# A change to a kernel

A Trainium2 kernel in Tile for eight cores. Each change is traced through the code before it is run; then its result is given, and at the end why.

## The inputs

From the reference program:

~~~python
kernel_name = 'mk_recurrent_d2_jaxref_r8_f7e1cc'
~~~

The reference program's inputs, by name, type and shape, before any split over the cores:

~~~text
L0_attn_x: bfloat16 [4, 256, 256]
L0_attn_Wq: bfloat16 [256, 256]
L0_attn_Wk: bfloat16 [256, 256]
L0_attn_Wv: bfloat16 [256, 256]
L0_attn_Wo: bfloat16 [256, 256]
L0_ffn_router_weight: bfloat16 [16, 256]
L0_ffn_router_bias: bfloat16 [16]
L0_ffn_gate_up_proj: bfloat16 [16, 256, 512]
L0_ffn_gate_up_proj_bias: bfloat16 [16, 512]
L0_ffn_down_proj: bfloat16 [16, 256, 256]
L0_ffn_down_proj_bias: bfloat16 [16, 256]
L1_attn_Wqk: bfloat16 [256, 256]
L1_attn_bqk: bfloat16 [256]
L1_attn_Wv: bfloat16 [256, 256]
L1_attn_bv: bfloat16 [256]
L1_attn_Wu: bfloat16 [256, 256]
L1_attn_bu: bfloat16 [256]
L1_attn_Wo: bfloat16 [256, 256]
L1_attn_bo: bfloat16 [256]
L1_attn_ln_g: bfloat16 [256]
L1_attn_ln_b: bfloat16 [256]
L1_ffn_router_w: bfloat16 [256, 32]
L1_ffn_w_gate: bfloat16 [32, 256, 96]
L1_ffn_w_up: bfloat16 [32, 256, 96]
L1_ffn_w_down: bfloat16 [32, 96, 256]
L1_ffn_ws_gate: bfloat16 [256, 512]
L1_ffn_ws_up: bfloat16 [256, 512]
L1_ffn_ws_down: bfloat16 [512, 256]
~~~

## The kernel

This version passes the check below. Parts that the changes do not touch are left out, as marked.

~~~python
import numpy as np
import ml_dtypes
from concourse import mybir
import concourse.bass as bass
AF = mybir.ActivationFunctionType
AL = mybir.AluOpType
AX = mybir.AxisListType
ET = mybir.EngineType
BF = mybir.dt.bfloat16
F16 = mybir.dt.float16
F32 = mybir.dt.float32
NEG = -1.0e30
SILU_CAP = 11.914 / (1.0 + np.exp(-11.914))
def input_shard_spec():
    return {
        "L0_attn_x": (("core_a", "core_b"), None, None),
        "L0_ffn_gate_up_proj": ("hbm", None, None),
        "L0_ffn_gate_up_proj_bias": ("hbm", None),
        "L0_ffn_down_proj": ("hbm", None, None),
    }
def _tables():
    bf = ml_dtypes.bfloat16
    ident = np.eye(128)
    blk = (np.arange(128)[:, None] // 16 == np.arange(128)[None, :] // 16)
    t16 = np.concatenate([ident, blk], 1).astype(np.float16)
    swap = np.zeros((128, 128))
    e = np.arange(128)
    swap[(e // 16) * 16 + (e % 16 + 8) % 16, e] = 1.0
    ip = np.concatenate([ident, swap], 1).astype(bf)
# ... lines 30 to 42 stand in the diff
        q = 2 * np.arange(64) + p
        m = np.where(key[None, 0:128] <= q[:, None], 0.0, NEG)
        msk[p, 0:64, 0:128] = m
        msk[p, 64:128, 0:128] = m
# ... lines 47 to 66 stand in the diff
    pair = (pid // 2) * 2
    mate = pair + rap
    with (
        tc.sbuf_pool(name="sb", bufs=1) as sb,
        tc.sbuf_pool(name="wk", bufs=3) as wk,
        tc.psum_pool(name="ps", bufs=1) as pp,
    ):
# ... lines 74 to 82 stand in the diff
            return sb.tile(shape, dt, name=name)
        oth_all = st([128, 8, 256], BF, "oth_all")
# ... lines 85 to 131 stand in the diff
        xo = st([128, 256], BF, "xo")
        SP.dma_start(out=xo[:], in_=ins["L0_attn_x"][0, bass.ds(par, 128, step=2), :])
        wqk1 = wsq("L1_attn_Wqk")
        wvu1 = st([128, 2, 512], BF, "wvu1")
        SP.dma_start(out=wvu1[:, :, 0:256], in_=ins["L1_attn_Wv"][:, :].rearrange("(c p) d -> p c d", p=128))
        SP.dma_start(out=wvu1[:, :, 256:512], in_=ins["L1_attn_Wu"][:, :].rearrange("(c p) d -> p c d", p=128))
        brow = st([1, 1024], BF, "brow")
        for i, n in enumerate(["L1_attn_bqk", "L1_attn_bv", "L1_attn_bu", "L1_attn_bo"]):
            SP.dma_start(out=brow[:, 256 * i:256 * i + 256], in_=ins[n][:].unsqueeze(0))
        wr1 = st([128, 2, 32], BF, "wr1")
        SP.dma_start(out=wr1[:], in_=ins["L1_ffn_router_w"][:, :].rearrange("(c p) d -> p c d", p=128))
        wg1 = st([128, 16, 4, 96], BF, "wg1")
        wu1 = st([128, 16, 4, 96], BF, "wu1")
        wd1 = st([128, 24, 256], BF, "wd1")
        wgr = ins["L1_ffn_w_gate"][:, :, :].rearrange("(k u) (p c) i -> (u p) k (c i)", u=2, c=4)
        wur = ins["L1_ffn_w_up"][:, :, :].rearrange("(k u) (p c) i -> (u p) k (c i)", u=2, c=4)
        wdr = ins["L1_ffn_w_down"][:, :, :].rearrange("e i h -> (e i) h").rearrange("(f p) h -> p f h", p=128)
        wsg = st([128, 2, 512], BF, "wsg")
# ... lines 150 to 169 stand in the diff
        G.memset(wrm[:], 0.0)
        onesb = st([1, 128], BF, "onesb")
        G.memset(onesb[:], 1.0)
        vv = st([128, 2, 16, 17], F16, "vv")
        G.memset(vv[:, :, :, 16:17], 1.0)
# ... lines 175 to 177 left out
        ):
            sems = list(cc.sems)
            AG = dict(repeat="R p f -> S p R f")
            def xchg(i, out, in_):
                inc = cc.remote_dma_broadcast_einops(out, in_, remote_sem=sems[i], **AG)
# ... lines 183 to 213 stand in the diff
                                op0=AL.subtract, op1=AL.mult)
            pt = pM(F16)
            ptv = pt[:, 0:512].rearrange("p (c k) -> p c k", c=2)
            for t in range(2):
                for c in range(2):
# ... lines 219 to 235 stand in the diff
                    V.max(out=t8[:, t], in_=lg[:, t])
                nm = st([128, nt], F32, name + "nm")
                V.tensor_scalar(out=nm[:], in0=t8[:, :, 0], scalar1=-1.0, scalar2=None, op0=AL.mult)
                ex = st([128, nt, n], F32, name + "ex")
                for t in range(nt):
                    S.activation(out=ex[:, t], in_=lg[:, t], func=AF.Exp, bias=nm[:, t:t + 1])
                return t8, ex
            def router_b(lg, t8, ex, n, nt, name):
                me = st([128, nt, n], F32, name + "me")
                sm = st([128, nt], F32, name + "sm")
                for t in range(nt):
                    V.scalar_tensor_tensor(out=me[:, t], in0=lg[:, t], scalar=t8[:, t, 3:4], in1=ex[:, t], op0=AL.is_ge,
                                           op1=AL.mult, accum_out=sm[:, t:t + 1])
                rc = st([128, nt], F32, name + "rc")
                V.reciprocal(rc[:], sm[:])
                o = st([128, nt, n], F16, name + "o")
                for t in range(nt):
                    V.tensor_scalar(out=o[:, t], in0=me[:, t], scalar1=rc[:, t:t + 1], scalar2=None, op0=AL.mult)
                return o
            lg = pM()
            lgv = lg[:, 0:32].rearrange("p (t e) -> p t e", t=2)
            for t in range(2):
# ... lines 258 to 315 stand in the diff
                    for f in range(2):
                        for c in range(2):
                            T.matmul(dst[:, 256 * f:256 * f + 256],
# ... lines 319 to 329 stand in the diff
                    if on_act:
# ... lines 331 to 336 stand in the diff
                V.tensor_scalar(out=gm[:], in0=gl[:], scalar1=float(SILU_CAP), scalar2=None, op0=AL.min)
                h = wk.tile([128, 512], F16, name="h")
                V.tensor_tensor(out=h[:], in0=u2[:], in1=gm[:], op=AL.mult)
                hs = st([128, 2, 256], F16, f"hs{e}")
                (G if pool_mul else V).tensor_tensor(out=hs[:], in0=h[:].rearrange("p (f t) -> p f t", f=2),
                                                     in1=scb[:, e:e + 1].broadcast_to([128, 2, 256]), op=AL.mult)
                hss[e] = hs
            def moe_down(e):
                for o in (1, 0):
# ... lines 346 to 475 stand in the diff
            px = pM(F16)
            for c in range(2):
                T.transpose(px[:, 128 * c:128 * c + 128], xn1[:, 128 * c:128 * c + 128], id16)
            mine1 = st([128, 2, 128], F16, "mine1")
            V.tensor_copy(mine1[:].rearrange("p c q -> p (c q)"), px[:, 0:256])
            px4 = pM(F16)
            xn4 = xn1[:].rearrange("t (p c) -> t c p", c=4)
            for c in range(4):
# ... lines 484 to 499 stand in the diff
            eq = st([128, 256], F32, "eq")
            S.activation(out=eq[:], in_=pq[:, 0:256], func=AF.Exp)
            t81, ex1 = router_a(lg1v, 32, 1, "r1")
            eq2 = st([128, 256], F32, "eq2")
            V.tensor_scalar(out=eq2[:], in0=eq[:], scalar1=1.0, scalar2=-1.0, op0=AL.min, op1=AL.add)
            qk = st([128, 256], BF, "qk")
            V.scalar_tensor_tensor(out=qk[:], in0=pq[:, 0:256], scalar=0.0, in1=eq2[:], op0=AL.max, op1=AL.add)
            cmb = router_b(lg1v, t81, ex1, 32, 1, "r1")[:, 0]
            hw = st([128, 32, 96], BF, "hw")
            hT = st([128, 24, 128], BF, "hT")
            z1 = pZ()
            def m1_gu(q):
                t = {}
                for w, nm in ((wg1, "g"), (wu1, "u")):
                    a, b = pM(), pM()
                    for c in range(4):
                        for u, dst in ((0, a), (1, b)):
                            T.matmul(dst[:, 0:384].rearrange("p (k i) -> p k i", i=96), x4[64 * u:64 * u + 64, c],
                                     w[64 * u:64 * u + 64, 4 * q:4 * q + 4, c], start=(c == 0), stop=(c == 3))
# ... lines 519 to 582 stand in the diff
                             start=(i == 0), stop=(i == 1))
            gu_ = st([128, 256], BF, "gu_")
            V.tensor_tensor(out=gu_[:], in0=vu[:, 256:512], in1=lng[:], op=AL.mult)
# ... lines 586 to 611 stand in the diff
            V.tensor_tensor(out=y1[:], in0=g1[:], in1=ps1[:, 0:256], op=AL.mult)
            ob = st([128, 256], BF, "ob")
            V.tensor_tensor(out=ob[:], in0=y1[:], in1=x1[:], op=AL.add)
# ... lines 615 to 617 left out
            SP.dma_start(out=ov[:, 0:2], in_=fv[:, 0:2])
            S.dma_start(out=ov[:, 2:4], in_=fv[:, 2:4])
~~~

## The check

Each version is built for the chip and then run in the instruction-level simulator with its race detector on. The run must end, and the outputs must be finite and agree with the reference within bounds. A version can fail by a data race, a semaphore race, a deadlock, NaN or inf, wrong values, a read of memory that it has not written, or a refusal by the build. The simulator fills memory that was never written with NaN and refuses most reads of bytes that still belong to an earlier tile. Tile gives a tile its slot at its first write; tiles of one tag take their slots in the order in which the code first writes them, while other ready work may be reordered; a deadlock over slots is found when the kernel is built.

## Change 1, to the kernel above

~~~diff
--- before.py
+++ after.py
@@ -30,13 +30,13 @@
     i = np.arange(128) % 8
     sign = np.where((np.arange(128) % 16) // 8 == 0, -1.0, 1.0)
     inv = 1.0 / 10000.0 ** (i / 8.0)
-    colm = (np.arange(128)[:, None] // 16 == np.arange(8)[None, :]).astype(np.float64)
-    csf = np.zeros((128, 520), np.float32)
-    key = np.array([128 * s + 2 * k + u for s in range(2) for u in range(2) for k in range(64)])
+    colm = (np.arange(128)[:, None] // 16 % 2 == np.arange(2)[None, :]).astype(np.float64)
+    csf = np.zeros((128, 514), np.float32)
+    key = np.arange(256)
     ang = inv[:, None] * key[None, :]
     csf[:, 0:256] = np.cos(ang)
     csf[:, 256:512] = np.sin(ang) * sign[:, None]
-    csf[:, 512:520] = colm
+    csf[:, 512:514] = colm
     msk = np.zeros((2, 128, 192))
     sele = np.zeros((2, 16, 8, 128), np.float16)
     for p in range(2):
@@ -47,20 +47,21 @@
         msk[p, :, 128:192] = m.T
         for k in range(8):
             sele[p, 8 * p + k, k, :] = 1.0
-    sel16 = np.zeros((16, 16, 128))
-    for j in range(16):
-        sel16[j, j, :] = -1.0
-    return t16, ip, csf, msk.astype(bf), sele, sel16.astype(bf)
+    selm = np.zeros((128, 4, 128))
+    for g in range(4):
+        for j in range(4):
+            selm[32 * g + j, j, :] = -1.0
+    return t16, ip, csf, msk.astype(bf), sele, selm.astype(bf)
 def kernel(tc, ins, outs):
     nc = tc.nc
     V, S, G, T, SP = nc.vector, nc.scalar, nc.gpsimd, nc.tensor, nc.sync
-    t16_n, ip_n, csf_n, msk_n, sele_n, sel16_n = _tables()
+    t16_n, ip_n, csf_n, msk_n, sele_n, selm_n = _tables()
     t16_d = nc.inline_tensor(t16_n, name="t16")
     ip_d = nc.inline_tensor(ip_n, name="ip")
     csf_d = nc.inline_tensor(csf_n, name="csf")
     msk_d = nc.inline_tensor(msk_n, name="msk")
     sele_d = nc.inline_tensor(sele_n, name="sele")
-    sel16_d = nc.inline_tensor(sel16_n, name="sel16")
+    selm_d = nc.inline_tensor(selm_n, name="selm")
     pid = nc.partition_id()
     par = pid % 2
     rap = (pid + 1) % 2
@@ -74,9 +75,7 @@
         def ps(tag, bufs, dt):
             return pp.tile([128, 512 if dt == F32 else 1024], dt, tag=tag, bufs=bufs, name="p" + tag)
         def pM(dt=F32):
-            return ps("M", 4, dt)
-        def pT(dt=F32):
-            return ps("T", 3, dt)
+            return ps("M", 7, dt)
         def pZ(dt=F32):
             return ps("Z", 1, dt)
         def st(shape, dt, name):
@@ -85,47 +84,50 @@
         kv_all = st([128, 8, 256], BF, "kv_all")
         fin = st([128, 8, 256], BF, "fin")
         xt = st([128, 2, 256], BF, "xt")
-        xr = ins["L0_attn_x"][0].rearrange("(s i o) d -> o i s d", s=2, o=2)
-        SP.dma_start(out=xt[0:64], in_=xr[0])
-        S.dma_start(out=xt[64:128], in_=xr[1])
+        SP.dma_start(out=xt[:], in_=ins["L0_attn_x"][0].rearrange("(s p) d -> p s d", p=128))
         ip = st([128, 256], BF, "ip")
-        SP.dma_start(out=ip[:], in_=ip_d[:, :])
+        S.dma_start(out=ip[:], in_=ip_d[:, :])
         idb = ip[:, 0:128]
-        t16 = st([128, 256], F16, "t16")
-        S.dma_start(out=t16[:], in_=t16_d[:, :])
-        id16 = t16[:, 0:128]
-        blk = t16[:, 128:256]
         def wsq(name, eng=SP):
             t = st([128, 2, 256], BF, "w_" + name)
             eng.dma_start(out=t[:], in_=ins[name][:, :].rearrange("(c p) d -> p c d", p=128))
             return t
         wk_ = wsq("L0_attn_Wk")
+        t16 = st([128, 256], F16, "t16")
+        S.dma_start(out=t16[:], in_=t16_d[:, :])
+        id16 = t16[:, 0:128]
+        blk = t16[:, 128:256]
         wq_ = wsq("L0_attn_Wq")
         wr = st([16, 256], BF, "wr")
-        SP.dma_start(out=wr[:], in_=ins["L0_ffn_router_weight"][:, :])
+        S.dma_start(out=wr[:], in_=ins["L0_ffn_router_weight"][:, :])
+        gub = st([8, 512], BF, "gub")
+        S.dma_start(out=gub[:], in_=ins["L0_ffn_gate_up_proj_bias"][:, :])
         rb = st([1, 16], BF, "rb")
         SP.dma_start(out=rb[:], in_=ins["L0_ffn_router_bias"][:].unsqueeze(0))
-        csf = st([128, 520], F32, "csf")
-        SP.dma_start(out=csf[:], in_=csf_d[:, :])
-        gub = st([128, 8, 2, 2], BF, "gub")
-        gubr = ins["L0_ffn_gate_up_proj_bias"][:, :].rearrange("e (f p g) -> p e f g", p=128, g=2)
-        for f in range(2):
-            SP.dma_start(out=gub[:, :, f], in_=gubr[:, :, f])
         wgu = st([128, 8, 2, 512], BF, "wgu")
         wd = st([128, 8, 2, 256], BF, "wd")
-        def ld_e(e):
+        def ld_g(e):
             SP.dma_start(out=wgu[:, e], in_=ins["L0_ffn_gate_up_proj"][e].rearrange("(c p) f -> p c f", p=128))
+        def ld_d(e):
             SP.dma_start(out=wd[:, e], in_=ins["L0_ffn_down_proj"][e].rearrange("(f p) h -> p f h", p=128))
-        ld_e(0)
+        csf = st([128, 514], F32, "csf")
+        SP.dma_start(out=csf[:], in_=csf_d[:, :])
+        ld_g(0)
         wv_ = wsq("L0_attn_Wv")
         sele = st([16, 8, 128], F16, "sele")
         SP.dma_start(out=sele[:], in_=sele_d[bass.ds(par, 1), :, :, :].rearrange("a p e f -> p (a e) f"))
+        ld_g(1)
         msk = st([128, 192], BF, "msk")
         SP.dma_start(out=msk[:], in_=msk_d[bass.ds(par, 1), :, :].rearrange("a p f -> p (a f)"))
-        sel16 = st([16, 16, 128], BF, "sel16")
-        SP.dma_start(out=sel16[:], in_=sel16_d[:, :, :])
-        for e in range(1, 8):
-            ld_e(e)
+        selm = st([128, 4, 128], BF, "selm")
+        SP.dma_start(out=selm[:], in_=selm_d[:, :, :])
+        ld_d(0)
+        ld_g(2)
+        ld_d(1)
+        for e in range(3, 8):
+            ld_g(e)
+            ld_d(e - 1)
+        ld_d(7)
         wo_ = wsq("L0_attn_Wo")
         db = st([16, 256], BF, "db")
         SP.dma_start(out=db[:], in_=ins["L0_ffn_down_proj_bias"][:, :])
@@ -150,20 +152,14 @@
         wsu = st([128, 2, 512], BF, "wsu")
         lng = st([128, 256], BF, "lng")
         lnb = st([128, 256], BF, "lnb")
-        for q in range(4):
+        def ld_q(q):
             ks = slice(4 * q, 4 * q + 4)
             SP.dma_start(out=wg1[:, ks].rearrange("p k c i -> p k (c i)"), in_=wgr[:, ks])
             SP.dma_start(out=wu1[:, ks].rearrange("p k c i -> p k (c i)"), in_=wur[:, ks])
-            if q == 0:
-                SP.dma_start(out=lng[:], in_=ins["L1_attn_ln_g"][:].unsqueeze(0).broadcast_to([128, 256]))
-                SP.dma_start(out=lnb[:], in_=ins["L1_attn_ln_b"][:].unsqueeze(0).broadcast_to([128, 256]))
             SP.dma_start(out=wd1[:, 6 * q:6 * q + 6], in_=wdr[:, 6 * q:6 * q + 6])
-            if q == 1:
-                SP.dma_start(out=wsg[:], in_=ins["L1_ffn_ws_gate"][:, :].rearrange("(c p) d -> p c d", p=128))
-                SP.dma_start(out=wsu[:], in_=ins["L1_ffn_ws_up"][:, :].rearrange("(c p) d -> p c d", p=128))
-        wo1 = wsq("L1_attn_Wo")
-        wsd = st([128, 4, 256], BF, "wsd")
-        SP.dma_start(out=wsd[:], in_=ins["L1_ffn_ws_down"][:, :].rearrange("(c p) d -> p c d", p=128))
+        ld_q(0)
+        SP.dma_start(out=wsg[:], in_=ins["L1_ffn_ws_gate"][:, :].rearrange("(c p) d -> p c d", p=128))
+        SP.dma_start(out=wsu[:], in_=ins["L1_ffn_ws_up"][:, :].rearrange("(c p) d -> p c d", p=128))
         nhalf = st([128, 2], F32, "nhalf")
         G.memset(nhalf[:], -0.5)
         wrm = st([128, 512], BF, "wrm")
@@ -183,31 +179,42 @@
                 cc.wait_inc(sems[i], inc, acquire=[out])
             dum = st([128, 1], F32, "dum")
             S.activation(out=dum[:], in_=nhalf[:, 0:1], func=AF.Exp)
-            wz = pM()
-            for _ in range(10):
-                T.matmul(wz[:], wrm[:, 0:128], wrm[:], start=True, stop=True)
+            def warm(n, w=512):
+                p_ = pM()
+                for _ in range(n):
+                    T.matmul(p_[:, 0:w], wrm[:, 0:128], wrm[:, 0:w], start=True, stop=True)
+            warm(7)
             def ln_stats(src, n, name):
                 stt_ = st([128, n, 6], F32, name + "s")
                 mv = st([128, n, 2], F32, name + "mv")
-                ve = st([128, n], F32, name + "ve")
                 rs = st([128, n], F32, name + "rs")
                 for t in range(n):
                     V.bn_stats(out=stt_[:, t], in_=src(t))
                 for t in range(n):
                     V.bn_aggr(out=mv[:, t], in_=stt_[:, t])
+                ve = st([128, n], F32, name + "ve")
                 V.tensor_scalar(out=ve[:], in0=mv[:, :, 1], scalar1=1e-5, scalar2=None, op0=AL.add)
                 G.tensor_tensor(out=rs[:], in0=ve[:], in1=nhalf[:, 0:n], op=AL.pow)
                 return mv, rs
             mv, rs = ln_stats(lambda t: xt[:, t], 2, "ln0")
-            def wT2(w, name, eng):
+            def wT2(w, name):
                 t = st([128, 2, 2, 2, 128], BF, name)
                 for c in range(2):
-                    p_ = pT()
+                    p_ = pM()
                     for e in range(2):
                         T.matmul(p_[:, 256 * e:256 * e + 256], w[:, e, 128 * c:128 * c + 128], ip[:], start=True, stop=True)
                     S.copy(t[:, c].rearrange("p a b k -> p (a b k)"), p_[:])
                 return t
-            wkT = wT2(wk_, "wkT", S)
+            wkT = wT2(wk_, "wkT")
+            wqT = wT2(wq_, "wqT")
+            pw = pM(BF)
+            for c in range(2):
+                T.transpose(pw[:, 16 * c:16 * c + 16], wr[:, 128 * c:128 * c + 128], idb[0:16, 0:16])
+            gubv = gub[:].rearrange("e (f k g) -> e f k g", f=2, g=2)
+            for f in range(2):
+                for g in range(2):
+                    T.transpose(pw[:, 32 + 16 * f + 8 * g:40 + 16 * f + 8 * g], gubv[:, f, :, g], idb[0:8, 0:8])
+            pgb = pw[:, 32:64].rearrange("p (f g e) -> p e f g", f=2, g=2)
             xn = st([128, 2, 256], F16, "xn")
             for t in range(2):
                 V.tensor_scalar(out=xn[:, t], in0=xt[:, t], scalar1=mv[:, t, 0:1], scalar2=rs[:, t:t + 1],
@@ -219,17 +226,16 @@
                     T.transpose(ptv[:, c, 128 * t:128 * t + 128], xn[:, t, 128 * c:128 * c + 128], id16)
             xT = st([128, 2, 256], F16, "xT")
             xnT = st([128, 2, 256], F16, "xnT")
-            S.copy(xnT[:], ptv)
-            pto = pt[:, 0:512].rearrange("p (c s u i) -> p c s u i", c=2, s=2, u=2)
+            pto = ptv.rearrange("p c (i u) -> p c i u", u=2)
             for o in range(2):
-                V.tensor_copy(xT[:, :, 128 * o:128 * o + 128].rearrange("p c (s i) -> p c s i", s=2).unsqueeze(3),
-                              pto[:, :, :, bass.ds(par if o == 0 else rap, 1), :])
-            pw = pT(BF)
-            for c in range(2):
-                T.transpose(pw[:, 16 * c:16 * c + 16], wr[:, 128 * c:128 * c + 128], idb[0:16, 0:16])
+                V.tensor_copy(xT[:, :, 128 * o:128 * o + 128].unsqueeze(3), pto[:, :, :, bass.ds(par if o == 0 else rap, 1)])
             wrT = st([128, 2, 16], BF, "wrT")
             S.copy(wrT[:], pw[:, 0:32].rearrange("p (c e) -> p c e", c=2))
-            wqT = wT2(wq_, "wqT", S)
+            S.copy(xnT[:], ptv)
+            gbs = st([128, 8, 2], F32, "gbs")
+            V.tensor_scalar(out=gbs[:], in0=pgb[:, :, :, 0], scalar1=1.702, scalar2=None, op0=AL.mult)
+            ub = st([128, 8, 2], F32, "ub")
+            V.tensor_scalar(out=ub[:], in0=pgb[:, :, :, 1], scalar1=1.0, scalar2=None, op0=AL.add)
             def router_a(lg, n, nt, name):
                 t8 = st([128, nt, 8], F32, name + "t8")
                 for t in range(nt):
@@ -258,58 +264,9 @@
                 for c in range(2):
                     T.matmul(lgv[:, t], xT[:, c, 128 * t:128 * t + 128], wrT[:, c], start=(c == 0), stop=False)
                 T.matmul(lgv[:, t], onesb[:], rb[:], start=False, stop=True)
-            cos, sin, colm = csf[:, 0:256], csf[:, 256:512], csf[:, 512:520]
-            def proj(w, v, rhs, n, dst):
-                for m in range(2):
-                    for c in range(2):
-                        T.matmul(dst[:, m], w[:, c, m, v], rhs(c), start=(c == 0), stop=(c == 1))
-            ka, kb = pT(), pT()
-            kav = ka[:].rearrange("p (m k) -> p m k", m=2)
-            kbv = kb[:].rearrange("p (m k) -> p m k", m=2)
-            proj(wkT, 0, lambda c: xnT[:, c], 256, kav)
-            proj(wkT, 1, lambda c: xnT[:, c], 256, kbv)
-            t8, ex = router_a(lgv, 16, 2, "r0")
-            kt1 = st([128, 2, 256], F32, "kt1")
-            kt2 = st([128, 2, 256], F32, "kt2")
-            V.tensor_tensor(out=kt1[:], in0=kav, in1=cos.unsqueeze(1).broadcast_to([128, 2, 256]), op=AL.mult)
-            V.tensor_tensor(out=kt2[:], in0=kbv, in1=sin.unsqueeze(1).broadcast_to([128, 2, 256]), op=AL.mult)
-            kT = st([128, 2, 256], F16, "kT")
-            G.tensor_tensor(out=kT[:], in0=kt1[:], in1=kt2[:], op=AL.add)
-            sc = router_b(lgv, t8, ex, 16, 2, "r0")
-            qab = pT()
-            qav = qab[:].rearrange("p (v m k) -> p v m k", v=2, m=2)
-            for v in range(2):
-                proj(wqT, v, lambda c: xT[:, c, 0:128], 128, qav[:, v])
-            cso = csf[:, 0:512].rearrange("p (v s o i) -> p v s o i", v=2, s=2, o=2)
-            qt = st([128, 2, 2, 128], F32, "qt")
-            for m in range(2):
-                V.tensor_tensor(out=qt[:, :, m].rearrange("p v (s i) -> p v s i", s=2).unsqueeze(3),
-                                in0=qav[:, :, m].rearrange("p v (s i) -> p v s i", s=2).unsqueeze(3),
-                                in1=cso[:, :, :, bass.ds(par, 1), :], op=AL.mult)
-            qT = st([128, 2, 128], F16, "qT")
-            V.tensor_tensor(out=qT[:], in0=qt[:, 0], in1=qt[:, 1], op=AL.add)
-            gbs = st([128, 8, 2], F32, "gbs")
-            V.tensor_scalar(out=gbs[:], in0=gub[:, :, :, 0], scalar1=1.702, scalar2=None, op0=AL.mult)
-            ub = st([128, 8, 2], F32, "ub")
-            V.tensor_scalar(out=ub[:], in0=gub[:, :, :, 1], scalar1=1.0, scalar2=None, op0=AL.add)
-            pst = pM(F16)
-            for t in range(2):
-                T.transpose(pst[0:16, 128 * t:128 * t + 128], sc[:, t], id16)
-            scT = st([16, 256], F16, "scT")
-            V.tensor_copy(scT[:], pst[0:16, 0:256])
-            scTo = scT[:, 0:128]
-            scb = st([128, 8, 256], F16, "scb")
-            def score_bc(k):
-                p_ = pT()
-                for i in range(2):
-                    T.matmul(p_[:, 256 * i:256 * i + 256], sele[:, 2 * k + i], scT[:], start=True, stop=True)
-                S.activation(out=scb[:, 2 * k:2 * k + 2].rearrange("p e t -> p (e t)"), in_=p_[:], func=AF.Copy, scale=1.0 / 1.702)
-            qbd = st([128, 2, 2, 8, 64], F16, "qbd")
-            def qbd_j(j):
-                V.tensor_scalar(out=qbd[:, :, :, j, :], in0=qT[:].rearrange("p c (s q) -> p s c q", s=2),
-                                scalar1=colm[:, j:j + 1], scalar2=None, op0=AL.mult)
             zz = pZ()
             hss = {}
+            scb = st([128, 8, 256], F16, "scb")
             def moe_gu(e):
                 pg, pu = pM(), pM()
                 for dst, gu in ((pg, 0), (pu, 1)):
@@ -319,11 +276,13 @@
                                      wgu[:, e, c, 256 * f:256 * f + 256].rearrange("p (k g) -> p k g", g=2)[:, :, gu],
                                      xT[:, c], start=(c == 0), stop=(c == 1))
                 return pg, pu
-            def moe_el(e, pg, pu, on_act, pool_mul):
+            def moe_g(e, pg):
                 gl = wk.tile([128, 512], F16, name="gl")
                 for f in range(2):
                     S.activation(out=gl[:, 256 * f:256 * f + 256], in_=pg[:, 256 * f:256 * f + 256], func=AF.Silu,
                                  scale=1.702, bias=gbs[:, e, f:f + 1])
+                return gl
+            def moe_u(e, pu, on_act):
                 u1 = wk.tile([128, 512], F16, name="u1")
                 for f in range(2):
                     fs = slice(256 * f, 256 * f + 256)
@@ -331,6 +290,8 @@
                         S.activation(out=u1[:, fs], in_=pu[:, fs], func=AF.Identity, bias=ub[:, e, f:f + 1])
                     else:
                         V.tensor_scalar(out=u1[:, fs], in0=pu[:, fs], scalar1=ub[:, e, f:f + 1], scalar2=8.0, op0=AL.add, op1=AL.min)
+                return u1
+            def moe_h(e, gl, u1, pool_mul):
                 u2 = wk.tile([128, 512], F16, name="u2")
                 V.tensor_scalar(out=u2[:], in0=u1[:], scalar1=8.0, scalar2=-6.0, op0=AL.min, op1=AL.max)
                 gm = wk.tile([128, 512], F16, name="gm")
@@ -346,130 +307,189 @@
                     for f in range(2):
                         T.matmul(zz[:, 256 * o:256 * o + 256], hss[e][:, f, 128 * o:128 * o + 128], wd[:, e, f],
                                  start=(e == 0 and o == 1 and f == 0), stop=(e == 7 and o == 0 and f == 1))
-            mx = st([128, 16], BF, "mx")
+            cos, sin, colm = csf[:, 0:256], csf[:, 256:512], csf[:, 512:514]
+            def proj(w, v, rhs, n, dst):
+                for m in range(2):
+                    for c in range(2):
+                        T.matmul(dst[:, m], w[:, c, m, v], rhs(c), start=(c == 0), stop=(c == 1))
+            t8, ex = router_a(lgv, 16, 2, "r0")
+            ka, kb = pM(), pM()
+            kav = ka[:].rearrange("p (m k) -> p m k", m=2)
+            kbv = kb[:].rearrange("p (m k) -> p m k", m=2)
+            proj(wkT, 0, lambda c: xnT[:, c], 256, kav)
+            proj(wkT, 1, lambda c: xnT[:, c], 256, kbv)
+            gu0 = moe_gu(0)
+            qab = pM()
+            qav = qab[:].rearrange("p (v m k) -> p v m k", v=2, m=2)
+            for v in range(2):
+                proj(wqT, v, lambda c: xT[:, c, 0:128], 128, qav[:, v])
+            kt1 = st([128, 2, 256], F32, "kt1")
+            kt2 = st([128, 2, 256], F32, "kt2")
+            V.tensor_tensor(out=kt1[:], in0=kav, in1=cos.unsqueeze(1).broadcast_to([128, 2, 256]), op=AL.mult)
+            sc = router_b(lgv, t8, ex, 16, 2, "r0")
+            V.tensor_tensor(out=kt2[:], in0=kbv, in1=sin.unsqueeze(1).broadcast_to([128, 2, 256]), op=AL.mult)
+            kT = st([128, 2, 256], F16, "kT")
+            G.tensor_tensor(out=kT[:], in0=kt1[:], in1=kt2[:], op=AL.add)
+            cso = csf[:, 0:512].rearrange("p (v i u) -> p v i u", v=2, u=2)
+            qt = st([128, 2, 2, 128], F32, "qt")
+            for m in range(2):
+                V.tensor_tensor(out=qt[:, :, m].unsqueeze(3), in0=qav[:, :, m].unsqueeze(3),
+                                in1=cso[:, :, :, bass.ds(par, 1)], op=AL.mult)
+            u_0 = moe_u(0, gu0[1], True)
+            g_0 = moe_g(0, gu0[0])
+            pst = pM(F16)
+            for t in range(2):
+                T.transpose(pst[0:16, 128 * t:128 * t + 128], sc[:, t], id16)
+            scT = st([16, 256], F16, "scT")
+            V.tensor_copy(scT[:], pst[0:16, 0:256])
+            qT = st([128, 2, 128], F16, "qT")
+            V.tensor_tensor(out=qT[:], in0=qt[:, 0], in1=qt[:, 1], op=AL.add)
+            def score_bc(k):
+                p_ = pM()
+                for i in range(2):
+                    T.matmul(p_[:, 256 * i:256 * i + 256], sele[:, 2 * k + i], scT[:], start=True, stop=True)
+                S.activation(out=scb[:, 2 * k:2 * k + 2].rearrange("p e t -> p (e t)"), in_=p_[:], func=AF.Copy, scale=1.0 / 1.702)
+            qbd = st([128, 2, 2, 2, 64], F16, "qbd")
+            for j in range(2):
+                V.tensor_scalar(out=qbd[:, :, :, j, :], in0=qT[:].rearrange("p c (s q) -> p s c q", s=2),
+                                scalar1=colm[:, j:j + 1], scalar2=None, op0=AL.mult)
+            mx = st([128, 128], BF, "mx")
+            G.memset(mx[:], 0.0)
             M0 = msk[:, 0:128].unsqueeze(1)
             MT = msk[:, 128:192].unsqueeze(1)
-            def s0_max(c):
-                p_ = pT()
-                for j2 in range(4):
-                    T.matmul(p_[:, 128 * j2:128 * j2 + 128], qbd[:, 0, c, 2 * j2:2 * j2 + 2, :], kT[:, c, 0:128], start=(j2 == 0), stop=False)
-                T.matmul(p_[:], idb, M0.broadcast_to([128, 4, 128]), start=False, stop=True)
-                V.tensor_reduce(out=mx[:, 4 * c:4 * c + 4], in_=p_[:].rearrange("p (j k) -> p j k", k=128), axis=AX.X, op=AL.max)
-            def s1_max(c, b):
-                p_ = pT()
-                for i in range(2):
-                    j2 = 2 * b + i
-                    T.matmul(p_[:, 256 * i:256 * i + 256], qbd[:, 1, c, 2 * j2:2 * j2 + 2, :], kT[:, c, :], start=(i == 0), stop=False)
-                pv = p_[:].rearrange("p (j k) -> p j k", k=256)
-                T.matmul(pv[:, :, 128:256], idb, M0.broadcast_to([128, 2, 128]), start=False, stop=True)
-                V.tensor_reduce(out=mx[:, 8 + 4 * c + 2 * b:10 + 4 * c + 2 * b], in_=pv, axis=AX.X, op=AL.max)
+            def s_max(slot):
+                nk = 128 * (slot + 1)
+                ts = [pM() for _ in range(4)]
+                for c in range(2):
+                    for g in range(4):
+                        rows = slice(32 * g, 32 * g + 32)
+                        T.matmul(ts[g][:, nk * c:nk * c + nk], qbd[rows, slot, c].rearrange("p h q -> p (h q)"), kT[rows, c, 0:nk],
+                                 start=(c == 0), stop=False)
+                for g in range(4):
+                    v = ts[g][:, 0:2 * nk].rearrange("p (c k) -> p c k", c=2)
+                    T.matmul(v[:, :, nk - 128:nk], idb, M0.broadcast_to([128, 2, 128]), start=False, stop=True)
+                    V.tensor_reduce(out=mx[:, 32 * g + 2 * slot:32 * g + 2 * slot + 2], in_=v, axis=AX.X, op=AL.max)
             pts = {}
-            def st_exp(s_, kt, c):
-                a = pT()
-                T.matmul(a[:], kT[:, c, 128 * kt:128 * kt + 128], qbd[:, s_, c], start=True, stop=False)
-                if kt == s_:
-                    T.matmul(a[:], idb, MT.broadcast_to([128, 8, 64]), start=False, stop=False)
-                for j2 in range(4):
-                    T.matmul(a[:, 128 * j2:128 * j2 + 128], sel16[:, 8 * s_ + 4 * c + j2], mT[:], start=False, stop=(j2 == 3))
-                e_ = st([128, 8, 64], F16, f"pt{s_}{kt}{c}")
-                S.activation(out=e_[:].rearrange("p h q -> p (h q)"), in_=a[:], func=AF.Exp, scale=0.25)
-                pts[s_, kt, c] = e_
-            gu = {}
-            gu[0] = moe_gu(0)
-            score_bc(0)
-            pv_ = pT()
-            wvp = pT()
-            wvT = st([128, 2, 256], BF, "wvT")
+            def st_exp(slot):
+                nt = slot + 1
+                ts = [pM() for _ in range(4)]
+                vs = [t[:, 0:256 * nt].rearrange("p (t c k) -> p t c k", t=nt, c=2) for t in ts]
+                for kt in range(nt):
+                    for c in range(2):
+                        for g in range(4):
+                            rows = slice(32 * g, 32 * g + 32)
+                            T.matmul(vs[g][:, kt, c], kT[rows, c, 128 * kt:128 * kt + 128],
+                                     qbd[rows, slot, c].rearrange("p h q -> p (h q)"), start=(kt == 0 and c == 0), stop=False)
+                for c in range(2):
+                    for g in range(4):
+                        rows = slice(32 * g, 32 * g + 32)
+                        T.matmul(vs[g][:, :, c], selm[rows, 2 * slot + c], mT[rows].unsqueeze(1).broadcast_to([32, nt, 128]),
+                                 start=False, stop=False)
+                for g in range(4):
+                    T.matmul(vs[g][:, slot].rearrange("p c (h q) -> p (c h) q", q=64), idb, MT.broadcast_to([128, 4, 64]),
+                             start=False, stop=True)
+                    e_ = st([128, nt, 2, 2, 64], F16, f"pt{slot}{g}")
+                    S.activation(out=e_[:].rearrange("p t c h q -> p (t c h q)"), in_=ts[g][:, 0:256 * nt], func=AF.Exp, scale=0.25)
+                    pts[slot, g] = e_
+            wvp = pM()
             for c in range(2):
                 for e in range(2):
                     T.matmul(wvp[:, 256 * c + 128 * e:256 * c + 128 * e + 128], wv_[:, e, 128 * c:128 * c + 128], idb, start=True, stop=True)
+            wvT = st([128, 2, 256], BF, "wvT")
             S.copy(wvT[:].rearrange("p c e -> p (c e)"), wvp[:])
-            for j in range(8):
-                qbd_j(j)
-            score_bc(1)
-            moe_el(0, *gu[0], True, True)
+            score_bc(0)
+            gu1 = moe_gu(1)
+            moe_h(0, g_0, u_0, True)
+            u_1 = moe_u(1, gu1[1], True)
+            g_1 = moe_g(1, gu1[0])
+            pv_ = pM()
             for t in range(2):
                 for c in range(2):
                     T.matmul(pv_[:, 256 * t:256 * t + 256], xnT[:, c, 128 * t:128 * t + 128], wvT[:, c], start=(c == 0), stop=(c == 1))
             S.copy(vv[:, :, :, 0:16], pv_[:].rearrange("p (t h d) -> p t h d", t=2, h=16))
-            gu[1] = moe_gu(1)
-            s0_max(0)
-            s0_max(1)
-            moe_el(1, *gu[1], True, True)
-            gu[2] = moe_gu(2)
+            s_max(0)
+            moe_h(1, g_1, u_1, True)
+            gu2 = moe_gu(2)
+            u_ = moe_u(2, gu2[1], True)
+            g_ = moe_g(2, gu2[0])
+            score_bc(1)
+            moe_h(2, g_, u_, True)
+            moe_down(0)
+            s_max(1)
+            gu3 = moe_gu(3)
+            moe_down(1)
+            u_ = moe_u(3, gu3[1], True)
+            g_ = moe_g(3, gu3[0])
             score_bc(2)
-            s1_max(0, 0)
-            s1_max(0, 1)
-            moe_down(0)
-            moe_el(2, *gu[2], True, True)
-            gu[3] = moe_gu(3)
-            score_bc(3)
-            s1_max(1, 0)
-            s1_max(1, 1)
-            moe_down(1)
-            moe_el(3, *gu[3], True, True)
-            pm = pT(BF)
-            T.transpose(pm[0:16, 0:128], mx[:], idb)
-            mT = st([16, 128], BF, "mT")
-            V.tensor_copy(mT[:], pm[0:16, 0:128])
-            for e in range(4, 8):
-                gu[e] = moe_gu(e)
-                moe_down(e - 2)
-                moe_el(e, *gu[e], e < 5, e < 7)
-            T.matmul(zz[:, 0:256], scTo, db[:], start=False, stop=False)
-            wop = pT()
-            woT = st([128, 2, 256], BF, "woT")
+            moe_h(3, g_, u_, True)
+            pm = pM(BF)
+            T.transpose(pm[:, 0:128], mx[:], idb)
+            mT = st([128, 128], BF, "mT")
+            V.tensor_copy(mT[:], pm[:, 0:128])
+            wop = pM()
             for c in range(2):
                 for e in range(2):
                     T.matmul(wop[:, 256 * c + 128 * e:256 * c + 128 * e + 128], wo_[:, e, 128 * c:128 * c + 128], idb, start=True, stop=True)
-            S.copy(woT[:].rearrange("p c e -> p (c e)"), wop[:])
-            st_exp(0, 0, 0)
-            st_exp(0, 0, 1)
+            woT = st([128, 2, 256], BF, "woT")
+            for e in range(4, 8):
+                gu = moe_gu(e)
+                moe_down(e - 2)
+                if e == 4:
+                    score_bc(3)
+                    S.copy(woT[:].rearrange("p c e -> p (c e)"), wop[:])
+                u_ = moe_u(e, gu[1], e < 6)
+                g_ = moe_g(e, gu[0])
+                moe_h(e, g_, u_, e < 7)
+            T.matmul(zz[:, 0:256], scT[:, 0:128], db[:], start=False, stop=False)
+            st_exp(0)
             moe_down(6)
             moe_down(7)
             oth = st([128, 256], BF, "oth")
             V.tensor_copy(oth[:], zz[:, 256:512])
             xchg(0, oth_all[:], oth[:])
-            st_exp(1, 0, 0)
-            st_exp(1, 0, 1)
-            st_exp(1, 1, 0)
-            st_exp(1, 1, 1)
+            st_exp(1)
             av = pM()
-            for s_, kt in ((0, 0), (1, 0), (1, 1)):
-                for h in range(16):
-                    T.matmul(av[64 * s_:64 * s_ + 64, 17 * h:17 * h + 17], pts[s_, kt, h // 8][:, h % 8], vv[:, kt, h],
-                             start=(kt == 0 and h == 0), stop=(kt == s_ and h == 15))
+            for s_ in range(2):
+                for kt in range(s_ + 1):
+                    for h in range(16):
+                        c, g, h2 = h // 8, h % 8 // 2, h % 2
+                        T.matmul(av[64 * s_:64 * s_ + 64, 17 * h:17 * h + 17], pts[s_, g][:, kt, c, h2], vv[:, kt, h],
+                                 start=(kt == 0 and h == 0), stop=(kt == s_ and h == 15))
             avv = av[:, 0:272].rearrange("p (h d) -> p h d", d=17)
             rcp = st([128, 16], F32, "rcp")
             V.reciprocal(rcp[:], avv[:, :, 16])
             on = st([128, 16, 16], F16, "on")
             V.tensor_tensor(out=on[:], in0=avv[:, :, 0:16], in1=rcp[:].unsqueeze(2).broadcast_to([128, 16, 16]), op=AL.mult)
             onf = on[:].rearrange("p h d -> p (h d)")
-            def transp2(src, dt, ident, name, eng):
-                p_ = pM(dt)
-                for c in range(2):
-                    T.transpose(p_[:, 128 * c:128 * c + 128], src[:, 128 * c:128 * c + 128], ident)
-                t = st([128, 2, 128], dt, name)
-                if eng is S:
-                    S.copy(t[:].rearrange("p c q -> p (c q)"), p_[:, 0:256])
-                else:
-                    eng.tensor_copy(t[:].rearrange("p c q -> p (c q)"), p_[:, 0:256])
-                return t
-            oT = transp2(onf, F16, id16, "oT", V)
+            warm(3)
+            poT = pM(F16)
+            for c in range(2):
+                T.transpose(poT[:, 128 * c:128 * c + 128], onf[:, 128 * c:128 * c + 128], id16)
+            oT = st([128, 2, 128], F16, "oT")
+            V.tensor_copy(oT[:].rearrange("p c q -> p (c q)"), poT[:, 0:256])
+            warm(2)
+            sps = pM()
+            for c in range(2):
+                T.matmul(sps[:, 0:256], oT[:, c], woT[:, c], start=(c == 0), stop=(c == 1))
+            warm(12)
             zs = st([128, 1, 256], F32, "zs")
             V.tensor_tensor(out=zs[:], in0=zz[:, 0:256].unsqueeze(1), in1=oth_all[:, bass.ds(mate, 1), :], op=AL.add)
-            sps = pM()
-            for c in range(2):
-                T.matmul(sps[:, 0:256], oT[:, c], woT[:, c], start=(c == 0), stop=(c == 1))
-            z = zs[:, 0]
+            V.memset(wg1[:, 8, 0, 0:1], 0.0)
             th = st([128, 256], F32, "th")
-            S.activation(out=th[:], in_=z, func=AF.Tanh, scale=0.5)
-            gz = st([128, 256], F32, "gz")
-            V.scalar_tensor_tensor(out=gz[:], in0=th[:], scalar=1.0, in1=z, op0=AL.add, op1=AL.mult)
+            S.activation(out=th[:], in_=zs[:, 0], func=AF.Tanh, scale=0.5)
+            w_ = st([128, 256], F32, "w_")
+            V.tensor_tensor(out=w_[:], in0=zs[:, 0], in1=sps[:, 0:256], op=AL.mult)
             y = st([128, 256], F32, "y")
-            V.tensor_tensor(out=y[:], in0=gz[:], in1=sps[:, 0:256], op=AL.mult)
+            V.scalar_tensor_tensor(out=y[:], in0=th[:], scalar=1.0, in1=w_[:], op0=AL.add, op1=AL.mult)
             x1 = st([128, 256], F32, "x1")
             V.scalar_tensor_tensor(out=x1[:], in0=y[:], scalar=0.5, in1=xo[:], op0=AL.mult, op1=AL.add)
+            ld_q(2)
+            SP.dma_start(out=lng[:], in_=ins["L1_attn_ln_g"][:].unsqueeze(0).broadcast_to([128, 256]))
+            SP.dma_start(out=lnb[:], in_=ins["L1_attn_ln_b"][:].unsqueeze(0).broadcast_to([128, 256]))
+            wo1 = wsq("L1_attn_Wo")
+            wsd = st([128, 4, 256], BF, "wsd")
+            SP.dma_start(out=wsd[:], in_=ins["L1_ffn_ws_down"][:, :].rearrange("(c p) d -> p c d", p=128))
+            ld_q(3)
             mv1, rs1 = ln_stats(lambda t: x1[:], 1, "ln1")
             xn1 = st([128, 256], F16, "xn1")
             V.tensor_scalar(out=xn1[:], in0=x1[:], scalar1=mv1[:, 0, 0:1], scalar2=rs1[:, 0:1], op0=AL.subtract, op1=AL.mult)
@@ -484,16 +504,16 @@
                 for u in range(2):
                     T.transpose(px4[64 * u:64 * u + 64, 128 * c:128 * c + 128], xn4[:, c, :], id16)
             x4 = st([128, 4, 128], F16, "x4")
-            S.copy(x4[:].rearrange("p c q -> p (c q)"), px4[:, 0:512])
-            lg1 = pT()
+            V.tensor_copy(x4[:].rearrange("p c q -> p (c q)"), px4[:, 0:512])
+            pq = pM()
+            for c in range(2):
+                T.matmul(pq[:, 0:256], mine1[:, c], wqk1[:, c], start=(c == 0), stop=False)
+            T.matmul(pq[:, 0:256], onesb[:], brow[:, 0:256], start=False, stop=True)
+            lg1 = pM()
             for c in range(2):
                 T.matmul(lg1[:, 0:32], mine1[:, c], wr1[:, c], start=(c == 0), stop=(c == 1))
             lg1v = lg1[:, 0:32].unsqueeze(1)
-            pq = pT()
-            for c in range(2):
-                T.matmul(pq[:, 0:256], mine1[:, c], wqk1[:, c], start=(c == 0), stop=False)
-            T.matmul(pq[:, 0:256], onesb[:], brow[:, 0:256], start=False, stop=True)
-            pvu = pT()
+            pvu = pM()
             for c in range(2):
                 T.matmul(pvu[:], mine1[:, c], wvu1[:, c], start=(c == 0), stop=False)
             T.matmul(pvu[:], onesb[:], brow[:, 256:768], start=False, stop=True)
@@ -519,64 +539,65 @@
                     t[nm] = (a, b)
                 return t
             def m1_el(q, t, pool):
+                sg_ = []
                 for u in range(2):
                     sgl = wk.tile([128, 384], BF, name="sgl", bufs=4)
                     S.activation(out=sgl[:], in_=t["g"][u][:, 0:384], func=AF.Silu)
+                    sg_.append(sgl)
+                for u in range(2):
                     h_ = wk.tile([128, 384], BF, name="h_", bufs=4)
-                    V.tensor_tensor(out=h_[:], in0=sgl[:], in1=t["u"][u][:, 0:384], op=AL.mult)
+                    V.tensor_tensor(out=h_[:], in0=sg_[u][:], in1=t["u"][u][:, 0:384], op=AL.mult)
                     es = slice(8 * q + u, 8 * q + 8, 2)
                     (G if pool else V).tensor_tensor(out=hw[:, es], in0=h_[:].rearrange("p (k i) -> p k i", i=96),
                                                      in1=cmb[:, es].unsqueeze(2).broadcast_to([128, 4, 96]), op=AL.mult)
-            def m1_tr(q, eng):
-                p_ = pT(BF)
-                hwf = hw[:].rearrange("p e i -> p (e i)")
-                for i in range(6):
-                    T.transpose(p_[:, 128 * i:128 * i + 128], hwf[:, 768 * q + 128 * i:768 * q + 128 * i + 128], idb)
-                dst = hT[:, 6 * q:6 * q + 6].rearrange("p f t -> p (f t)")
+            hwf = hw[:].rearrange("p e i -> p (e i)")
+            def m1_tr(f0, n, eng):
+                p_ = pM(BF)
+                for i in range(n):
+                    T.transpose(p_[:, 128 * i:128 * i + 128], hwf[:, 128 * (f0 + i):128 * (f0 + i) + 128], idb)
+                dst = hT[:, f0:f0 + n].rearrange("p f t -> p (f t)")
                 if eng is S:
-                    S.copy(dst, p_[:, 0:768])
+                    S.copy(dst, p_[:, 0:128 * n])
                 else:
-                    V.tensor_copy(dst, p_[:, 0:768])
-            def m1_down(q):
-                for i in range(6):
-                    T.matmul(z1[:, 0:256], hT[:, 6 * q + i], wd1[:, 6 * q + i], start=(q == 0 and i == 0), stop=(q == 3 and i == 5))
-            t_ = m1_gu(0)
+                    V.tensor_copy(dst, p_[:, 0:128 * n])
+            def m1_down(f0, n):
+                for f in range(f0, f0 + n):
+                    T.matmul(z1[:, 0:256], hT[:, f], wd1[:, f], start=(f == 0), stop=(f == 23))
+            g0 = m1_gu(0)
             vu = st([128, 512], BF, "vu")
             S.activation(out=vu[:], in_=pvu[:], func=AF.Silu)
-            m1_el(0, t_, True)
-            pkv = pT()
+            m1_el(0, g0, True)
+            pkv = pM()
             for c in range(2):
                 T.matmul(pkv[:, 128 * c:128 * c + 128], qk[:, 128 * c:128 * c + 128], vu[:, 128 * c:128 * c + 128], start=True, stop=True)
             kvm = st([128, 2, 128], BF, "kvm")
             V.tensor_tensor(out=kvm[:], in0=pkv[:, 0:256].rearrange("p (c k) -> p c k", c=2),
                             in1=blk.unsqueeze(1).broadcast_to([128, 2, 128]), op=AL.mult)
             xchg(1, kv_all[:], kvm[:].rearrange("p c q -> p (c q)"))
-            t_ = m1_gu(1)
-            sg, su = pT(), pT()
+            g1_ = m1_gu(1)
+            m1_el(1, g1_, True)
+            sg, su = pM(), pM()
             for dst, w in ((sg, wsg), (su, wsu)):
                 for f in range(4):
                     for c in range(2):
                         T.matmul(dst[:, 128 * f:128 * f + 128], w[:, c, 128 * f:128 * f + 128], mine1[:, c], start=(c == 0), stop=(c == 1))
-            m1_el(1, t_, True)
-            m1_tr(0, S)
-            m1_down(0)
-            t_ = m1_gu(2)
             sgs = st([128, 512], F32, "sgs")
             S.activation(out=sgs[:], in_=sg[:], func=AF.Silu)
             hsh = st([128, 4, 128], BF, "hsh")
             V.tensor_tensor(out=hsh[:].rearrange("p f q -> p (f q)"), in0=sgs[:], in1=su[:], op=AL.mult)
-            for f in range(4):
-                T.matmul(z1[:, 0:256], hsh[:, f], wsd[:, f], start=False, stop=False)
-            pq1 = pT(BF)
+            m1_tr(0, 6, S)
+            pq1 = pM(BF)
             for c in range(2):
                 T.transpose(pq1[:, 128 * c:128 * c + 128], qk[:, 128 * c:128 * c + 128], idb)
             qT1 = st([128, 2, 128], BF, "qT1")
             V.tensor_copy(qT1[:].rearrange("p c q -> p (c q)"), pq1[:, 0:256])
-            m1_el(2, t_, True)
-            m1_tr(1, S)
-            m1_down(1)
-            t_ = m1_gu(3)
-            po = pT()
+            g2_ = m1_gu(2)
+            m1_down(0, 6)
+            m1_el(2, g2_, True)
+            for f in range(4):
+                T.matmul(z1[:, 0:256], hsh[:, f], wsd[:, f], start=False, stop=False)
+            m1_tr(6, 6, S)
+            po = pM()
             for c in range(2):
                 for i in range(2):
                     T.matmul(po[:, 128 * c:128 * c + 128], qT1[:, c], kv_all[:, bass.ds(pair + i, 1), 128 * c:128 * c + 128],
@@ -586,26 +607,29 @@
             bu_ = st([128, 256], BF, "bu_")
             V.tensor_tensor(out=bu_[:], in0=vu[:, 256:512], in1=lnb[:], op=AL.mult)
             mvo, rso = ln_stats(lambda t: po[:, 0:256], 1, "lno")
-            m1_el(3, t_, False)
+            g3_ = m1_gu(3)
+            m1_down(6, 6)
             on1 = st([128, 256], BF, "on1")
             V.tensor_scalar(out=on1[:], in0=po[:, 0:256], scalar1=mvo[:, 0, 0:1], scalar2=rso[:, 0:1], op0=AL.subtract, op1=AL.mult)
             o1a = st([128, 256], BF, "o1a")
             V.tensor_tensor(out=o1a[:], in0=on1[:], in1=gu_[:], op=AL.mult)
             o1 = st([128, 256], BF, "o1")
             V.tensor_tensor(out=o1[:], in0=o1a[:], in1=bu_[:], op=AL.add)
-            m1_tr(2, S)
-            m1_tr(3, V)
-            m1_down(2)
-            m1_down(3)
+            m1_el(3, g3_, False)
+            m1_tr(12, 6, S)
             po1 = pM(BF)
             for c in range(2):
                 T.transpose(po1[:, 128 * c:128 * c + 128], o1[:, 128 * c:128 * c + 128], idb)
             o1T = st([128, 2, 128], BF, "o1T")
-            V.tensor_copy(o1T[:].rearrange("p c q -> p (c q)"), po1[:, 0:256])
+            S.copy(o1T[:].rearrange("p c q -> p (c q)"), po1[:, 0:256])
+            m1_down(12, 6)
+            m1_tr(18, 3, V)
+            m1_tr(21, 3, S)
             ps1 = pM()
             for c in range(2):
                 T.matmul(ps1[:, 0:256], o1T[:, c], wo1[:, c], start=(c == 0), stop=False)
             T.matmul(ps1[:, 0:256], onesb[:], brow[:, 768:1024], start=False, stop=True)
+            m1_down(18, 6)
             g1 = st([128, 256], F32, "g1")
             S.activation(out=g1[:], in_=z1[:, 0:256], func=AF.Silu)
             y1 = st([128, 256], F32, "y1")
~~~

### Trace

1. Inventory of the diff, in order.
   - Tables: `colm` goes to 2 columns, `csf` to 514, `key` to natural order; `sel16` becomes `selm` [128,4,128].
   - PSUM: tags `M` 4 and `T` 3 become `M` 7; `Z` stays 1.
   - Loads: `xt` in natural token order, `gub` as [8,512], split `ld_g`/`ld_d`, a function `ld_q` in place of the `for q in range(4)` loop, and later loads of `lng`, `lnb`, `wo1`, `wsd`.
   - `warm`, `wT2` on `pM`, `pw` also holding transposed biases, and `xT` taken by parity.
   - `moe_el` split into `moe_g`, `moe_u`, `moe_h`; `s_max` and `st_exp` on 32-row groups; `mx`/`mT` 128 wide.
   - Gate: `V.memset(wg1[:, 8, 0, 0:1], 0.0)`, `zs`, `y`, then the late loads.
   - Layer 1: `m1_el` in two loops, `m1_tr`/`m1_down` by (f0, n), reordering.

2. PSUM space. Each tile is [128,512] F32 or 1024 two-byte columns, 2 KiB, one bank. 7 + 1 = 8 banks, which the Trainium skill's PSUM page gives as the total. It fits.

3. Slots of `M`. Can a request need a slot whose release lies behind it? At `qab` the live tiles are `lg`, `ka`, `kb`, two of `gu0` and `qab`: six; `pw` and `pt` have their last readers (`gbs`, `ub`, `xT`, `xnT`) earlier in the code. `s_max(0)` asks for four after `wvp`, `score_bc(0)`, `gu1` and `pv_`, all of whose readers are already written. `wop` is read at `e == 4`, with only `moe_gu(4)` and one `score_bc` tile beside it. In layer 1, `m1_gu(0)` holds four beside `pvu`; `m1_gu(3)` holds four beside `po`. No count reaches eight with a reader still to come.

4. Token order. `ptv.rearrange("p c (i u) -> p c i u", u=2)` sends token 2i+u to (i,u); `xT[:, :, 0:128]` takes u = `par`. `xo` is loaded with `bass.ds(par, 128, step=2)`, the same order. `cso` uses the same split, and `key = np.arange(256)` serves both `csf` and the mask test `key <= 2i+p`. For slot 1, keys 128..255 against queries 128+2i+p give the same mask. These agree.

5. Head groups. With `colm` = partition//16 % 2, `qbd[rows, slot, c]` for rows 32g..32g+31 holds heads 8c+2g and 8c+2g+1. `s_max` writes `mx` columns 32g+2·slot and the next, for c = 0 and 1. First trip g=0, slot=0: columns 0,1; last g=3, slot=1: 98,99. The transpose makes these rows of `mT`; `selm[32g+j, j] = -1` with j = 2·slot+c picks exactly row 32g+2·slot+c. The other columns come from `G.memset(mx[:], 0.0)`, so no NaN meets the zeros of `selm`. The reader `pts[s_, g][:, kt, c, h2]` with c=h//8, g=h%8//2, h2=h%2 names the same head: h=0 gives (0,0,0), h=9 gives (1,0,1), h=15 gives (1,3,1).

6. Row tiles and banks. Do two row tiles write one bank at once? The skill's PSUM page warns that different row tiles may not. Group g writes only `ts[g]`, its own bank; the following `idb` matmul uses all 128 rows and so shares its rows with group g, and the skill's TensorE page has matmuls start and complete in program order. The `start=(kt == 0 and c == 0)` flag is set once per bank, and later columns find cleared bits and overwrite. Closed.

7. Bias transposes. `T.transpose(pw[:, 32 + 16 * f + 8 * g:40 + ...])` takes [8,128] in and gives [128,8] out, an even count of 2-byte elements at a 4-byte boundary; `pgb` reads column 32+16f+8g+e. `gub` is loaded before this. The ranges are 32..39, 40..47, 48..55 and 56..63, with `wr` at 0..31. Right.

8. The weight loads of layer 1. Before, `for q in range(4)` wrote `wg1[:, 4q:4q+4]`, `wu1[:, 4q:4q+4]` and `wd1[:, 6q:6q+6]` for q = 0, 1, 2, 3. Now the body is `def ld_q(q)`, and the calls have to cover the same four values. The printed calls are `ld_q(0)` before `wsg`, `ld_q(2)` after `x1`, and `ld_q(3)` after `wsd`. Is q = 1 called anywhere? The hunk of `ld_q(0)` goes on with `wsg`, `wsu`, `nhalf`, `wrm`. The left-out lines 175 to 177 and 615 to 617 belong to the earlier version too, in which the name `ld_q` does not exist, so they cannot call it. No call with 1 exists.

9. Consequence of step 8. Written by k: `wg1` and `wu1` have 0..3 (q=0), 8..11 (q=2), 12..15 (q=3); 4..7 have no writer. `wd1` has 0..5 and 12..23; 6..11 have none. The memset touches k = 8 only. `g1_ = m1_gu(1)` reads `w[64 * u:64 * u + 64, 4 * q:4 * q + 4, c]`, that is k = 4..7, and `m1_down(6, 6)` reads `wd1[:, 6]` to `wd1[:, 11]`. The tiles already have their slots from `ld_q(0)`, so the reads have addresses and nothing to wait on for these bytes.

10. What lies in those bytes? `wg1`, `wu1` and `wd1` come from `sb`, `bufs=1`, each under its own name, so no earlier tile owned the place and the refusal of foreign bytes does not apply. Memory never written holds NaN. The matmul multiplies it by `x4`, the accumulators become NaN, and `sgl`, `h_`, `hw[:, 8:16]` follow. `m1_tr(6, 6, S)` copies that into `hT`, and `m1_down` adds it to `z1`; `g1 = Silu(z1)` multiplies into `y1` and `ob`, the output. Every core and every schedule takes this path.

11. Remaining places, briefly. The memset precedes `ld_q(2)` in code and overlaps its destination at k = 8, so that load follows it and overwrites the zero. `lng`, `lnb`, `wo1`, `wsd` are loaded before their readers in code. `m1_tr(18, 3, V)` and `(21, 3, S)` together cover f = 18..23, and `stop=(f == 23)` falls on the last. `moe_down(e - 2)` for e = 4..7 gives 2..5, with 0, 1 before and 6, 7 after: all eight.

12. Weighing. Slots, banks, head indices and token order close. The missing `ld_q(1)` is certain on all schedules. It is a read of never-written memory in cause; since the simulator fills such bytes with NaN and refuses only another tile's bytes, the forecast is that it shows as NaN from the matmuls of `m1_gu(1)` on, with the never-written-read label as the near alternative.

Verdict before the run: it produces NaN or inf (chance of passing: 3 in 100).

### Result

The version read memory that it had not written, or went out of bounds.

~~~text
concourse.bass_interp.WorkerFailure: Worker process crashed during simulation: 1 (exit code 1), 2 (exit code 1), 3 (exit code 1), 4 (exit code 1), 5 (exit code 1), 6 (exit code 1), 7 (exit code 1), 8 (exit code 1)
Worker 1 raised RuntimeError: Attempt to read data for sbuf tensor wg1_175 (id: 31) accessed memory that's uninitialized
(The other workers' errors are in this exception's `raised`, and on stderr.)
~~~

## Trying a fix

Step 8 found it: no call gives `ld_q` the value 1. The uninitialized `wg1` of the message, printed as `wg1_175`, fits `m1_gu(1)` reading k = 4..7; `wu1` 4..7 and `wd1` 6..11 lack writers too. The simulator refused the read before any NaN arose.

~~~diff
--- before.py
+++ after.py
@@ -159,4 +159,5 @@
             SP.dma_start(out=wd1[:, 6 * q:6 * q + 6], in_=wdr[:, 6 * q:6 * q + 6])
         ld_q(0)
+        ld_q(1)
         SP.dma_start(out=wsg[:], in_=ins["L1_ffn_ws_gate"][:, :].rearrange("(c p) d -> p c d", p=128))
         SP.dma_start(out=wsu[:], in_=ins["L1_ffn_ws_up"][:, :].rearrange("(c p) d -> p c d", p=128))
~~~

With `ld_q(1)` beside `ld_q(0)`, the four calls cover k = 0..15 of `wg1` and `wu1` and 0..23 of `wd1`, all before their readers in code. No tile or PSUM slot is added, and the gate at k = 8 stays with `ld_q(2)`. The remaining risk is a second fault in the row-group attention or the reordered tail, which the refused read may have hidden; the trace closed those places. Chance of passing: 88 in 100.

The patched version passed the check.

The pass confirms that the missing call was the whole fault the check saw; the patched version was not run on a chip. The patch cures it: `ld_q(1)` gives `wg1`, `wu1` and `wd1` the bytes they lacked, and the gate on `ld_q(2)` stays. It gives up no part of the change. The call could also stand after the load of `wsu`, still before its readers in code.

## Why change 1 failed

The rule that decides comes from the message: the simulator refuses most reads of SBUF bytes that nothing wrote, as "uninitialized". Before the change, the trip q = 1 of `for q in range(4):` wrote these bytes.

The message gives neither instruction nor columns, so `m1_gu(1)` is likely rather than stated; it is the first printed read of unwritten `wg1`. A chip would be harmed: a quarter of the routed expert weights of layer 1 would be whatever SBUF held (not run).

The trace in hindsight. The cause was right, but the manner of failing was not: the trace expected NaN, and the run stopped at the read itself. Steps 8 and 9 decided the cause.

Step 10 does not hold from "The matmul multiplies it by `x4`" on: the read raised a RuntimeError, so no product was formed from those bytes and no NaN from them reached the output.

Step 12 does not hold in "refuses only another tile's bytes": the message refuses bytes as "uninitialized" and names no earlier tile.

The patched version has the same slots, heads, masks and token order, so its pass settles the doubts of steps 2 to 7 for the simulator. Step 8 reasoned about left-out lines, and the repair bears it out.

To carry over. When a loop of loads becomes a function called at scattered places, list the calls against the old loop's range and the slices each one writes. The simulator refuses an SBUF slice left unwritten when its first read is a plain matmul's, before any NaN can spread.
